# A change to a kernel

A Trainium2 kernel in raw Bass. Each change is traced through the code before it is run; then its result is given, and at the end why.

## The inputs

From the reference program:

~~~python
kernel_name = 'mk_conv_attn_hybrid_d4_conv_nchw512_r4_a5e32b'
~~~

The reference program's inputs, by name, type and shape:

~~~text
x: float32 [4, 128, 16, 16]
L0_conv_norm_gamma: float32 [128]
L0_conv_norm_beta: float32 [128]
L0_conv_wq: float32 [128, 128]
L0_conv_bq: float32 [128]
L0_conv_wk: float32 [128, 128]
L0_conv_bk: float32 [128]
L0_conv_wv: float32 [128, 128]
L0_conv_bv: float32 [128]
L0_conv_wp: float32 [128, 128]
L0_conv_bp: float32 [128]
L1_conv_squeeze_w: float32 [16, 128]
L1_conv_squeeze_b: float32 [16]
L1_conv_expand1x1_w: float32 [64, 16]
L1_conv_expand1x1_b: float32 [64]
L1_conv_expand3x3_w: float32 [64, 16, 3, 3]
L1_conv_expand3x3_b: float32 [64]
L2_attn_Wq: float32 [128, 128]
L2_attn_Wk: float32 [128, 128]
L2_attn_Wv: float32 [128, 128]
L2_attn_Wo: float32 [128, 128]
L2_ffn_weight: float32 [128, 128]
L2_ffn_bias: float32 [128]
L3_attn_W_K: float32 [8, 16, 128]
L3_attn_W_Q: float32 [8, 16, 128]
L3_attn_W_V: float32 [8, 16, 128]
L3_attn_W_O: float32 [128, 128]
L3_ffn_W_router: float32 [128, 8]
L3_ffn_W1: float32 [8, 128, 512]
L3_ffn_b1: float32 [8, 512]
L3_ffn_W2: float32 [8, 512, 128]
L3_ffn_b2: float32 [8, 128]
~~~

## The kernel

This version passes the check below. Parts that the changes do not touch are left out, as marked.

~~~python
from contextlib import ExitStack
import concourse.bass as bass
from concourse import mybir
ALU = mybir.AluOpType
ACT = mybir.ActivationFunctionType
AX = mybir.AxisListType
F32 = mybir.dt.float32
BF16 = mybir.dt.bfloat16
F32R = mybir.dt.float32r
U32 = mybir.dt.uint32
C = 128
B, HH, WW = 4, 16, 16
T = HH * WW
TT = T // 128
NT = B * TT
HEADS, HD = 8, 16
HP = 32
HG = 4
SQ = 16
PW = WW + 2
E, HID = 8, 512
HC = HID // 128
UNITS = 6
TOK = B * T
BLOCKS = 2 * E
NEG = -1e30
ROUND = 1.5 * 2.0 ** 23
WIDTHS = dict(
# ... lines 29 to 33 left out
AT = {}
# ... lines 35 to 38 left out
PACKED = _at
EARLY = AT["aq"]
GAMMA, BETA, BQ, BK, BV, BP, BSQ, BCONV = range(8)
def build(nc, x, packed, b1, b2, w1, w2, routes, out):
    with ExitStack() as ctx:
        attention_memory = ExitStack()
        def sb(name, shape, dt=F32, scope=ctx):
            return scope.enter_context(nc.sbuf_tensor(name, shape, dt))
        def each(name, shape, dt=F32, n=B, scope=ctx):
            return [sb(f"{name}{i}", shape, dt, scope) for i in range(n)]
        def sem(name):
            return ctx.enter_context(nc.semaphore(name))
        def sems(name, n=B):
            return [sem(f"{name}{i}") for i in range(n)]
        bank = [ctx.enter_context(nc.psum_tensor(f"bank{i}", [128, 512], F32)) for i in range(8)]
        two = [bank[4 * (n % 2) + 2 * (n // 2):][:2] for n in range(B)]
        lane = [bank[4 * (n % 2):][:4] for n in range(B)]
        h_bank = [lane[0][0], lane[0][1], lane[1][0], lane[1][1]]
        y_bank = lane[0][2:4]
        r_bank = lane[1][2:4]
        pk = sb("pk", [128, PACKED])
        def const(name, lo=0, hi=None):
            return pk[:, AT[name] + lo:AT[name] + (WIDTHS[name] if hi is None else hi)]
        def vec(i):
            return pk[:, AT["vecs"] + i:AT["vecs"] + i + 1]
        ident = const("ident")
        ident_bf = sb("ident_bf", [128, 128], BF16)
        masks_bf = {n: sb(f"{n}_bf", [128, 512], BF16) for n in ("band0", "band1", "causal0", "causal1")}
        neghalf = sb("neghalf", [128, B])
        bq_scaled = sb("bq_scaled", [128, 1])
        w_sum = sb("w_sum", [128, 2])
        w_mean = sb("w_mean", [128, 2])
        w_less = sb("w_less", [128, 128])
        w_eff = sb("w_eff", [128, 128])
        cmv = sb("cmv", [128, B, 2])
# ... lines 74 to 97 left out
        ht = each("ht", [128, TT, 128])
        hT = each("hT", [128, T])
        fy = each("fy", [128, TT, 128])
        fz = each("fz", [128, TT, 128])
# ... lines 102 to 118 left out
        attention_memory.close()
        hb = each("hb", [128, HC, 512], n=2)
        hhi = each("hhi", [128, HC, 512], F32R, n=2)
        hlo = each("hlo", [128, HC, 512], F32R, n=2)
        yc = each("yc", [128, 512], n=2)
        comb_b = each("comb_b", [128, TOK], n=2)
        xhi = sb("xhi", [128, TOK], F32R)
        xlo = sb("xlo", [128, TOK], F32R)
        b2s = sb("b2s", [128, E])
        b1s = each("b1s", [128, HC], n=2)
        w_raw = each("w_raw", [128, 2, HID], n=2)
        w_hi = each("w_hi", [128, 2, HID], F32R, n=2)
        w_lo = each("w_lo", [128, 2, HID], F32R, n=2)
        acc = sb("acc", [128, TOK])
        consts_in, consts2_in, bias_in, out_stored = sem("consts_in"), sem("consts2_in"), sem("bias_in"), sem("out_stored")
        x_in = sems("x_in")
# ... lines 135 to 147 left out
        ln_ve, ln_rstd, ln_h, lnT_full, lnT_ready = (
            sem(n) for n in ("ln_ve", "ln_rstd", "ln_h", "lnT_full", "lnT_ready"))
# ... lines 150 to 155 left out
        ffn_full, ffn_copied, quantized, ffn_step, x3_ready = (
            sem(n) for n in ("ffn_full", "ffn_copied", "quantized", "ffn_step", "x3_ready"))
        lg_full, lg_ready, xlo01_ready, xlo23_ready = (
            sem(n) for n in ("lg_full", "lg_ready", "xlo01_ready", "xlo23_ready"))
        gap_ready, exp_gap, comb_ready, combT_full, combT_ready, routes_stored = (
            sem(n) for n in ("gap_ready", "exp_gap", "comb_ready", "combT_full", "combT_ready", "routes_stored"))
# ... lines 162 to 164 left out
        h_full, h_ready, hlo_ready = sem("h_full"), sem("h_ready"), sem("hlo_ready")
        hhi_ready = [sem("hhi_even_ready"), sem("hhi_odd_ready")]
        y_full, yc_ready, acc_ready = sem("y_full"), sem("yc_ready"), sem("acc_ready")
        A_WQ, A_WK, A_WV, A_WO = ([const(f"{layer}{n}") for layer in "ac"] for n in "qkvo")
        A_MASK = [[masks_bf["band0"], masks_bf["band1"]], [masks_bf["causal0"], masks_bf["causal1"]]]
        PAIRS = ((0, 1), (2, 3))
        PHASES = [(a, ns) for a in range(2) for ns in PAIRS]
        NORMS = [(0, n) for n in range(B)] + [(j, n) for ns in PAIRS for j in (1, 2) for n in ns] + [
            (3, n) for n in range(B)]
        ASIDE = (None, 1, 1, 3)
        STATS_STEP, NORM_STEP, TURN_STEP, PRODUCT_STEP, NEXT_STEP = 1, 2, 3, 4, 6
        def normed(j, n):
            return NORMS.index((j, n)) + 1
        def norm_bank(j, n):
            return (two[n][0], lane[n][2], lane[n][0], lane[n][2])[j]
        def other(n):
            return (n + 2) % B
        def unit_query(u):
            return 0 if u < 2 else 1
        def unit_heads(u):
            return range(4 * u, 4 * u + 4) if u < 2 else range(2 * (u - 2), 2 * (u - 2) + 2)
        def tiles(ap):
            return ap.rearrange("q (i c) -> q i c", i=TT)
        block = ctx.enter_context(nc.Block())
        @block.sync
        def _(sp):
            for n in range(B):
                sp.dma_start(xs[n][:, :], x[n]).then_inc(x_in[n], 16)
            sp.dma_start(pk[:, EARLY:PACKED], packed[:, EARLY:PACKED]).then_inc(consts2_in, 16)
            sp.dma_start(b2s[:, :], b2).then_inc(bias_in, 16)
            def load_weights(e, s):
                sp.dma_start(w_raw[s][:, 0, :], w1[bass.ds(e, 1)].rearrange("e c h -> c (e h)")).then_inc(w1_in[s], 16)
                sp.dma_start(w_raw[s][:, 1, :].rearrange("p (j c) -> p j c", j=HC),
                             w2[bass.ds(e, 1)].rearrange("e (j p) c -> p (e j) c", p=128)).then_inc(w2_in[s], 16)
            def load_biases(e, s):
                sp.dma_start(b1s[s][:, :], b1[bass.ds(e, 1)].rearrange("e p j -> p (e j)")).then_inc(b1_in[s], 16)
            def load_routes(e, s):
                sp.dma_start(comb_b[s][:, :], routes[bass.ds(e, 1)].to_broadcast([128, TOK])).then_inc(comb_in[s], 16)
# ... lines 203 to 227 left out
            for h in range(2):
                sp.wait_ge(acc_ready, BLOCKS - 1 + h)
                for b in range(2 * h, 2 * h + 2):
                    sp.dma_start(out[b], acc[:, b * T:(b + 1) * T]).then_inc(out_stored, 16)
            sp.wait_ge(out_stored, 16 * B)
        @block.gpsimd
        def _(pool):
            G = nc.gpsimd
# ... lines 236 to 240 left out
            def power(j, n):
                pool.wait_ge(ln_ve, normed(j, n))
                G.tensor_tensor(rstd[n][:, :], ve[n][:, :], neghalf[:, 0:TT], ALU.pow).then_inc(ln_rstd, 1)
            def add_quantized(n):
                pool.wait_ge(quantized, n + 1)
                G.tensor_tensor(fz[n][:, :, :], fz[n][:, :, :], fy[n][:, :, :], ALU.subtract).then_inc(ffn_step, 1)
                pool.wait_ge(ffn_step, n + 1)
                G.tensor_tensor(fz[n][:, :, :], fz[n][:, :, :], fy[n][:, :, :], ALU.add).then_inc(ffn_step, 1)
                pool.wait_ge(ffn_step, n + 2)
                G.tensor_tensor(t[n][:, :, :], t[n][:, :, :], fz[n][:, :, :], ALU.add).then_inc(x3_ready, 1)
            def lower_tokens(n):
                cols = slice(n * T, (n + 1) * T)
                pool.wait_ge(lnT_ready, normed(3, n))
                G.tensor_tensor(xlo[:, cols], hT[n][:, :], xhi[:, cols].bitcast(F32), ALU.subtract
                                ).then_inc(xlo01_ready, 1)
            def masked_keys(a, n):
                pool.wait_ge(aqk_ready, a * B + n + 1)
                for h in range(HG, HEADS):
                    last = G.tensor_scalar(kM[n % 2][:, h, :], k[n][:, :], const("headmask", h, h + 1), 1.0,
                                           ALU.mult, ALU.mult)
                last.then_inc(kM2_ready, 1)
# ... lines 262 to 264 left out
            def lower_weights(e2, s, layer):
                pool.wait_ge((w1hi_ready, w2hi_ready)[layer], e2 + (s + 1))
                G.tensor_tensor(w_lo[s][:, layer, :], w_raw[s][:, layer, :], w_hi[s][:, layer, :].bitcast(F32),
                                ALU.subtract).then_inc((w1_ready, w2_ready)[layer], 1)
# ... lines 269 to 273 left out
            for a, ns in PHASES:
                for n in ns:
                    masked_keys(a, n)
                if (a, ns) == PHASES[0]:
                    for s in range(2):
                        for layer in range(2):
                            lower_weights(0, s, layer)
                    continue
                before = [other(n) for n in ns]
                if (a, ns) == PHASES[-1]:
                    for n in before:
                        power(3, n)
                    for n in before:
                        lower_tokens(n)
                else:
                    for n in before:
                        power(1, n)
                    add_quantized(before[0])
                    for n in before:
                        power(2, n)
            for n in PAIRS[1]:
                power(3, n)
            def add_up(e2, i):
                pool.wait_ge(yc_ready, e2 * 2 + (i + 1))
                cols = slice((i % 2) * 512, (i % 2 + 1) * 512)
                G.tensor_tensor(acc[:, cols], acc[:, cols], yc[i % 2][:, :], ALU.add).then_inc(acc_ready, 1)
            with pool.Fori(0, E // 2 - 1) as it:
                for i in range(4):
# ... lines 302 to 305 left out
                        lower_weights(it * 2 + 2, i // 2, 1)
            for i in range(4):
                add_up(E - 2, i)
        @block.scalar
        def _(act):
            act.dma_start(pk[:, 0:EARLY], packed[:, 0:EARLY]).then_inc(consts_in, 16)
            act.wait_ge(consts_in, 16)
            nc.scalar.activation(bq_scaled[:, :], vec(BQ), ACT.Copy, scale=float(C) ** -0.5).then_inc(act_pre, 1)
            act.wait_ge(act_pre, 1)
            act.wait_ge(pool_pre, 1 + 2 * B)
            def copy(dst, src, scale=1.0):
                return nc.scalar.activation(dst, src, ACT.Copy, scale=scale)
            def turned(j, n):
                act.wait_ge(lnT_full, normed(j, n))
                if j == 3:
                    copy(acc[:, n * T:(n + 1) * T], norm_bank(j, n)[:, T:2 * T])
                    copy(xhi[:, n * T:(n + 1) * T], norm_bank(j, n)[:, 0:T])
                copy(hT[n][:, :], norm_bank(j, n)[:, 0:T]).then_inc(lnT_ready, 1)
            def queries_keys(a, n):
                act.wait_ge(aqkv_full, a * B + n + 1)
                copy(q[n][:, :], lane[n][0][:, 0:T], float(HD) ** -0.5)
                copy(k[n][:, :], lane[n][0][:, T:2 * T]).then_inc(aqk_ready, 1)
            def exps(a, n, u):
                act.wait_ge(max_ready[n], a * UNITS + u + 1)
                if u >= 2:
                    act.wait_ge(pT_full[n], a * UNITS + u - 1)
                width = 128 if u < 2 else 256
                for i, h in enumerate(unit_heads(u)):
                    last = nc.scalar.activation(
                        prob[n][:, u % 2, i * width:(i + 1) * width],
                        lane[n][u % 2][:, i * width:(i + 1) * width], ACT.Exp,
                        bias=negmax[n][:, unit_query(u), h:h + 1], accum_out=sums[n][:, unit_query(u), h:h + 1])
                last.then_inc(exp_done[n], 1)
            def probs_turned(a, n, u):
                act.wait_ge(pT_full[n], a * UNITS + u + 1)
                copy(probT[n][:, u % 2, :], lane[n][2][:, :]).then_inc(pT_ready[n], 1)
            def units(a, ns, aside):
                for u in range(UNITS + 1):
                    for n in ns:
                        if aside and (u, n) in ((TURN_STEP - 1, ns[1]), (TURN_STEP, ns[0])):
                            turned(aside, other(n ^ 1))
                        if u >= 1 and (u - 1) % 2 == 1:
                            probs_turned(a, n, u - 1)
                        if u < UNITS:
                            exps(a, n, u)
            def inverse_sums_turned(a, n):
                act.wait_ge(rT_full, a * B + n + 1)
                copy(rT[n % 2][:, :], lane[n][2][:, :]).then_inc(rT_ready, 1)
            for n in range(B):
                act.wait_ge(qk_full, n + 1)
# ... lines 356 to 366 left out
            for n in range(B):
                act.wait_ge(pT0_full, n + 1)
                copy(probT[n][:, 0, :], two[n][1][:, :]).then_inc(pT0_ready, 1)
            for n in range(B):
                act.wait_ge(av0_full, n + 1)
# ... lines 372 to 387 left out
            for p, (a, ns) in enumerate(PHASES):
# ... lines 389 to 396 left out
                units(a, ns, ASIDE[p])
            for n in PAIRS[1]:
                inverse_sums_turned(1, n)
            def hidden(e2, i):
                s = i // 2
                if i % 2 == 0:
                    act.wait_ge(b1_in[s], e2 * 8 + 16)
                for j in range(HC):
                    act.wait_ge(h_full, e2 * (2 * HC) + (i * HC + j + 1))
                    nc.scalar.activation(hb[i % 2][:, j, :], h_bank[j][:, :], ACT.Relu, bias=b1s[s][:, j:j + 1]
                                         ).then_inc(h_ready, 1)
                    if j % 2 == 0:
                        nc.scalar.activation(hhi[i % 2][:, j, :], h_bank[j][:, :], ACT.Relu, bias=b1s[s][:, j:j + 1]
                                             ).then_inc(hhi_ready[0], 1)
            def turn_routes():
                act.wait_ge(combT_full, 1)
                for h in range(2):
                    last = copy(combT[:, h * 512:(h + 1) * 512], r_bank[h][0:E, :])
                last.then_inc(combT_ready, 1)
            def expert_pair(e2, first=False):
                for i in range(1 if first else 0, 4):
                    if i >= 2 or not first:
                        act.wait_ge(y_full, e2 * 2 + (i - 1))
                    hidden(e2, i)
                    if i == 1 and first:
                        turn_routes()
            hidden(0, 0)
            for n in PAIRS[1]:
                turned(3, n)
            act.wait_ge(gap_ready, 1)
            nc.scalar.activation(gap[:, :], gap[:, :], ACT.Exp).then_inc(exp_gap, 1)
            expert_pair(0, first=True)
            with act.Fori(1, E // 2) as it:
                expert_pair(it * 2)
        @block.tensor
        def _(pe):
            mm = nc.tensor.matmul
            def group_stats(j):
                pe.wait_ge(cs_ready, j + 1)
                mm(two[0][1][:, 0:2 * B], const("group"), cmv[:, :, :], start=True, stop=True).then_inc(gs_ready, 1)
            def turn(j, n):
                pe.wait_ge(ln_h, normed(j, n))
                for i in range(TT):
                    last = nc.tensor.transpose(norm_bank(j, n)[:, i * 128:(i + 1) * 128], ht[n][:, i, :], ident)
                    if j == 3:
                        last = nc.tensor.transpose(norm_bank(j, n)[:, T + i * 128:T + (i + 1) * 128], t[n][:, i, :],
                                                   ident)
                last.then_inc(lnT_full, 1)
            def product(j, n):
                pe.wait_ge(lnT_ready, normed(j, n))
                for i in range(TT):
                    if j == 1:
                        last = mm(lane[n][2][:, T + i * 128:T + (i + 1) * 128], hT[n][:, i * 128:(i + 1) * 128],
                                  w_eff[:, :], start=True, stop=True)
                    else:
                        last = mm(lane[n][2][:, i * E:(i + 1) * E], hT[n][:, i * 128:(i + 1) * 128],
                                  const("router"), start=True, stop=True)
                last.then_inc(ffn_full if j == 1 else lg_full, 1)
            def project(a, n):
                pe.wait_ge(lnT_ready, normed(2 * a, n))
                mm(lane[n][0][:, 0:T], A_WQ[a], hT[n][:, :], start=True, stop=True)
                mm(lane[n][0][:, T:2 * T], A_WK[a], hT[n][:, :], start=True, stop=True)
                for i in range(TT):
                    last = mm(lane[n][1][:, i * 128:(i + 1) * 128], hT[n][:, i * 128:(i + 1) * 128], A_WV[a],
                              start=True, stop=True)
                last.then_inc(aqkv_full, 1)
            def scores(a, n, u):
                if u == 0:
                    pe.wait_ge(kM_ready, a * B + n + 1)
                    pe.wait_ge(av_ready, a * B + n + 1)
                if u == 1:
                    pe.wait_ge(kM2_ready, a * B + n + 1)
                if u >= 2:
                    pe.wait_ge(exp_done[n], a * UNITS + u - 1)
                width = 128 if u < 2 else 256
                i, heads = unit_query(u), unit_heads(u)
                dst = lane[n][u % 2]
                mm(dst[:, :], ident_bf[:, :], A_MASK[a][i][:, :], start=True, stop=False, skip_group_check=True)
                mm(dst[:, :], q[n][:, i * 128:(i + 1) * 128], kM[n % 2][:, heads[0]:heads[-1] + 1, 0:width],
                   start=False, stop=True, skip_group_check=True).then_inc(s_full[n], 1)
            def turn_probs(a, n, u, aside):
                pe.wait_ge(exp_done[n], a * UNITS + u + 1)
                if u > 0:
                    pe.wait_ge(pT_ready[n], a * UNITS + u)
                elif (a, n // 2) == (0, 0):
                    pe.wait_ge(lnT_ready, normed(0, other(n)))
                else:
                    pe.wait_ge(t_ready, a * B + n - 1)
                if aside and u + 1 == TURN_STEP:
                    pe.wait_ge(lnT_ready, normed(aside, other(n)))
                if aside and u + 1 == PRODUCT_STEP:
                    pe.wait_ge(ffn_copied if aside == 1 else lg_ready, other(n) + 1)
                for i in range(4):
                    last = nc.tensor.transpose(lane[n][2][:, i * 128:(i + 1) * 128],
                                               prob[n][:, u % 2, i * 128:(i + 1) * 128], ident)
                last.then_inc(pT_full[n], 1)
            def mix(a, n, u):
                pe.wait_ge(pT_ready[n], a * UNITS + u + 1)
                key_tiles = 1 if u < 2 else 2
                for kt in range(key_tiles):
                    for i, h in enumerate(unit_heads(u)):
                        g, r = divmod(h, HG)
                        col = (2 * g + unit_query(u)) * 128
                        at = (i * key_tiles + kt) * 128
                        last = mm(lane[n][3][HP * r:HP * r + HP, col:col + 128], vh[n][:, kt, h, :],
                                  probT[n][:, u % 2, at:at + 128],
                                  start=(kt == 0), stop=(kt == key_tiles - 1), tile_position=(0, HP * r))
                if u == UNITS - 1:
                    last.then_inc(av_full, 1)
            def turn_inverse_sums(a, n):
                pe.wait_ge(rb_ready, a * B + n + 1)
                for g in range(2):
                    for i in range(TT):
                        col = (2 * g + i) * 128
                        last = nc.tensor.transpose(
                            lane[n][2][:, col:col + 128],
                            rb[n % 2][:, i, HG * g:HG * g + HG, :].rearrange("q h d -> q (h d)"), ident)
                last.then_inc(rT_full, 1)
            def project_out(a, n):
                pe.wait_ge(attn_ready, a * B + n + 1)
                for i in range(TT):
                    for g in range(2):
                        last = mm(lane[n][2][:, i * 128:(i + 1) * 128], attnT[n % 2][:, 2 * g + i, :],
                                  A_WO[a][:, g * 128:(g + 1) * 128], start=(g == 0), stop=(g == 1))
                last.then_inc(wo_full, 1)
# ... lines 522 to 542 left out
            for n in range(B):
                pe.wait_ge(hn_ready, n + 1)
                mm(two[n][0][:, 0:T], const("wq"), hn[n][:, :], start=True, stop=True)
                mm(two[n][0][:, T:2 * T], const("wk"), hn[n][:, :], start=True, stop=True).then_inc(qk_full, 1)
                for i in range(TT):
                    last = mm(two[n][1][:, i * 128:(i + 1) * 128], hn[n][:, i * 128:(i + 1) * 128], const("wv"),
# ... lines 549 to 565 left out
            for n in range(B):
                pe.wait_ge(pT0_ready, n + 1)
                for kt in range(TT):
                    last = mm(two[n][0][:, 0:T], v0[n][:, kt * 128:(kt + 1) * 128],
                              probT[n][:, 0, kt * T:(kt + 1) * T], start=(kt == 0), stop=(kt == TT - 1))
                last.then_inc(av0_full, 1)
            for n in range(B):
                pe.wait_ge(at0_ready, n + 1)
                mm(two[n][0][:, 0:T], const("wp"), at0[n][:, :], start=True, stop=True).then_inc(proj0_full, 1)
            group_stats(1)
            for n in range(B):
                pe.wait_ge(hn_ready, B + n + 1)
                mm(two[n][1][0:96, 0:T], const("squeeze"), hn[n][:, :], start=True, stop=True).then_inc(sq_full, 1)
            pe.wait_ge(w_sums_ready, 1)
            mm(two[0][0][:, 0:2], const("mean"), w_sum[:, :], start=True, stop=True).then_inc(w_means_ready, 1)
            pe.wait_ge(w_mean_read, 1)
            for n in range(B):
                pe.wait_ge(spad_ready, n + 1)
                for dy in range(3):
                    last = mm(two[n][0][:, 0:T], const("conv")[0:96, dy * 128:(dy + 1) * 128],
                              spad[n][:, dy:dy + HH, 1:1 + WW], start=(dy == 0), stop=(dy == 2))
                last.then_inc(conv_full, 1)
# ... lines 588 to 597 left out
            for p, (a, ns) in enumerate(PHASES):
# ... lines 599 to 607 left out
                for u in range(1, UNITS + 2):
                    unit_step(a, ns, u, ASIDE[p], PHASES[p - 1][0] if p else None)
            for n in PAIRS[1]:
                turn_inverse_sums(1, n)
            def hidden(e2, i, first=False):
                s, h = divmod(i, 2)
                cols = slice(h * 512, (h + 1) * 512)
                if h == 0:
                    pe.wait_ge(w1_ready, e2 + (s + 1))
                for j in range(HC):
                    if not first:
                        pe.wait_ge(h_ready, e2 * (2 * HC) + (i * HC + j + 1 - HC))
                        if j % 2 == 0:
                            pe.wait_ge(hhi_ready[0], e2 * HC + (2 * i - 2 + j // 2 + 1))
                    chunk = slice(j * 128, (j + 1) * 128)
                    mm(h_bank[j][:, :], w_hi[s][:, 0, chunk], xhi[:, cols], start=True, stop=False)
                    mm(h_bank[j][:, :], w_hi[s][:, 0, chunk], xlo[:, cols], start=False, stop=False)
                    mm(h_bank[j][:, :], w_lo[s][:, 0, chunk], xhi[:, cols], start=False, stop=True).then_inc(h_full, 1)
            def down(e2, i, first):
                s, h = divmod(i, 2)
                if i >= 2 or not first:
                    pe.wait_ge(yc_ready, e2 * 2 + (i - 1))
                if h == 0:
                    pe.wait_ge(w2_ready, e2 + (s + 1))
                for j in range(HC):
                    chunk = slice(j * 128, (j + 1) * 128)
                    pe.wait_ge(hhi_ready[j % 2], e2 * HC + (2 * i + j // 2 + 1))
                    mm(y_bank[i % 2][:, :], w_hi[s][:, 1, chunk], hhi[i % 2][:, j, :], start=(j == 0), stop=False)
                    mm(y_bank[i % 2][:, :], w_lo[s][:, 1, chunk], hhi[i % 2][:, j, :], start=False, stop=False)
                    pe.wait_ge(hlo_ready, e2 * (2 * HC) + (i * HC + j + 1))
                    last = mm(y_bank[i % 2][:, :], w_hi[s][:, 1, chunk], hlo[i % 2][:, j, :],
                              start=False, stop=(j == HC - 1))
                last.then_inc(y_full, 1)
            pe.wait_ge(xlo01_ready, 2)
            hidden(0, 0, first=True)
            for n in PAIRS[1]:
                project_out(1, n)
            for n in PAIRS[1]:
                turn(3, n)
            for n in PAIRS[1]:
                product(3, n)
            pe.wait_ge(xlo23_ready, 2)
            def turn_routes():
                pe.wait_ge(comb_ready, 1)
                for i in range(NT):
                    last = nc.tensor.transpose(r_bank[i // 4][0:E, (i % 4) * 128:(i % 4 + 1) * 128], comb[:, i, :], ident)
                last.then_inc(combT_full, 1)
            def expert_pair(e2, first=False, final=False):
                for i in range(4):
                    if i < 3:
                        hidden(e2, i + 1)
                    elif not final:
                        hidden(e2 + 2, 0)
                    if i == 0 and first:
                        turn_routes()
                        pe.wait_ge(lg_ready, B)
                    down(e2, i, first)
            expert_pair(0, first=True)
            with pe.Fori(1, E // 2 - 1) as it:
                expert_pair(it * 2)
            expert_pair(E - 2, final=True)
        @block.vector
        def _(dve):
            V = nc.vector
            count = [0]
            def step(ins):
                count[0] += 1
                ins.then_inc(dve_step, 1)
                dve.wait_ge(dve_step, count[0])
            def mark(ins):
                count[0] += 1
                ins.then_inc(dve_step, 1)
                return count[0]
            def channel_stats(j, src):
                done = {}
                for n in range(B):
                    if j == 0:
                        dve.wait_ge(x_in[n], 16)
                    done[n] = mark(V.bn_stats(stats[n][:, 0, :], src[n][:, :]))
                for n in range(B):
                    dve.wait_ge(dve_step, done[n])
                    done[n] = mark(V.bn_aggr(cmv[:, n, :], stats[n][:, 0, :]))
                dve.wait_ge(dve_step, done[B - 1])
                step(V.tensor_tensor(csq[:, :], cmv[:, :, 0], cmv[:, :, 0], ALU.mult))
                V.tensor_tensor(cmv[:, :, 1], cmv[:, :, 1], csq[:, :], ALU.add).then_inc(cs_ready, 1)
            def group_variance(j, eps):
                dve.wait_ge(gs_ready, j + 1)
                step(V.tensor_copy(gmv[:, :, :], two[0][1][:, 0:2 * B].rearrange("c (n s) -> c n s", n=B)))
                step(V.tensor_tensor(gsq[:, :], gmv[:, :, 0], gmv[:, :, 0], ALU.mult))
                V.scalar_tensor_tensor(gve[:, :], gmv[:, :, 1], eps, gsq[:, :], ALU.add, ALU.subtract
                                       ).then_inc(ve_ready, 1)
            def norm_variance(ns):
                done = {}
                for n in ns:
                    for i in range(TT):
                        last = V.bn_stats(stats[n][:, i, :], t[n][:, i, :])
                    done[n] = mark(last)
                for n in ns:
                    dve.wait_ge(dve_step, done[n])
                    for i in range(TT):
                        last = V.bn_aggr(mv[n][:, i, :], stats[n][:, i, :])
                    done[n] = mark(last)
                for n in ns:
                    dve.wait_ge(dve_step, done[n])
                    V.tensor_scalar(ve[n][:, :], mv[n][:, :, 1], 1e-5, None, ALU.add).then_inc(ln_ve, 1)
            def norm(j, n):
                dve.wait_ge(ln_rstd, normed(j, n))
                for i in range(TT):
                    last = V.tensor_scalar(ht[n][:, i, :], t[n][:, i, :], mv[n][:, i, 0:1], rstd[n][:, i:i + 1],
                                           ALU.subtract, ALU.mult)
                last.then_inc(ln_h, 1)
            def keys_values(a, n):
                dve.wait_ge(aqkv_full, a * B + n + 1)
                V.tensor_copy(vh[n][:, :, :, 0:HD],
                              lane[n][1][:, 0:T].rearrange("k (t h d) -> k t h d", t=TT, h=HEADS)).then_inc(av_ready, 1)
                dve.wait_ge(aqk_ready, a * B + n + 1)
                for h in range(HG):
                    last = V.tensor_scalar(kM[n % 2][:, h, :], k[n][:, :], const("headmask", h, h + 1), None, ALU.mult)
                last.then_inc(kM_ready, 1)
            def largest(a, n, u):
                dve.wait_ge(s_full[n], a * UNITS + u + 1)
                heads = unit_heads(u)
                V.tensor_reduce(negmax[n][:, unit_query(u), heads[0]:heads[-1] + 1],
                                lane[n][u % 2][:, :].rearrange("q (h k) -> q h k", h=len(heads)),
                                AX.X, ALU.max, negate=True).then_inc(max_ready[n], 1)
            def units(a, ns, aside, a_before):
                before = [other(n) for n in ns]
                for u in range(UNITS + 1):
                    if u == 1 and a_before is not None:
                        for n in ns:
                            largest(a, n, u)
                        for n in before:
                            add_attention(a_before, n)
                    for n in ns:
                        if u == NORM_STEP and aside:
                            norm(aside, other(n))
                        if u == PRODUCT_STEP and aside == 1:
                            dve.wait_ge(ffn_full, other(n) + 1)
                            V.tensor_tensor(fy[other(n)][:, :, :], tiles(lane[n][2][:, T:2 * T]), tiles(const("fb")),
                                            ALU.add).then_inc(ffn_copied, 1)
                        if u == PRODUCT_STEP and aside == 3:
                            logits(other(n))
                        if u < UNITS and not (u == 1 and a_before is not None):
                            largest(a, n, u)
                        if u >= 1 and (u - 1) % 2 == 0:
                            dve.wait_ge(pT_full[n], a * UNITS + u)
                            V.tensor_copy(probT[n][:, (u - 1) % 2, :], lane[n][2][:, :]).then_inc(pT_ready[n], 1)
                    if u == STATS_STEP and aside:
                        norm_variance(before)
                    if u == PRODUCT_STEP and aside == 1:
                        quantize(before)
                    if u == NEXT_STEP - 1 and aside == 1:
                        add_quantized(before[1])
                    if u == NEXT_STEP and aside == 1:
                        dve.wait_ge(x3_ready, before[0] // 2 + 1)
                        norm_variance(before)
            def inverse_sums(a, n):
                dve.wait_ge(exp_done[n], (a + 1) * UNITS)
                step(V.reciprocal(rinv[n][:, :, :], sums[n][:, :, :]))
                V.tensor_copy(rb[n % 2][:, :, :, :], rinv[n][:, :, :].unsqueeze(3).to_broadcast([128, TT, HEADS, HP])
                              ).then_inc(rb_ready, 1)
            def normalize(a, n):
                dve.wait_ge(rT_ready, a * B + n + 1)
                dve.wait_ge(av_full, a * B + n + 1)
                V.tensor_tensor(attnT[n % 2][:, :, :], lane[n][3][:, :].rearrange("d (n q) -> d n q", n=HG),
                                rT[n % 2][:, :].rearrange("d (n q) -> d n q", n=HG), ALU.mult).then_inc(attn_ready, 1)
            def add_attention(a, n):
                dve.wait_ge(wo_full, a * B + n + 1)
                V.tensor_tensor(t[n][:, :, :], tiles(lane[n][2][:, 0:T]), t[n][:, :, :], ALU.add).then_inc(t_ready, 1)
                dve.wait_ge(t_ready, a * B + n + 1)
            def quantize(ns):
                for n in ns:
                    dve.wait_ge(ffn_copied, n + 1)
                    done[n] = mark(V.tensor_scalar(fz[n][:, :, :], fy[n][:, :, :], -1.0, 1.0, ALU.max, ALU.min))
                for n in ns:
                    dve.wait_ge(dve_step, done[n])
                    done[n] = mark(V.tensor_scalar(fz[n][:, :, :], fz[n][:, :, :], 7.0, ROUND, ALU.mult, ALU.add))
                for n in ns:
                    dve.wait_ge(dve_step, done[n])
                    V.tensor_scalar(fz[n][:, :, :], fz[n][:, :, :], ROUND, 1.0 / 7.0,
                                    ALU.subtract, ALU.mult).then_inc(quantized, 1)
            def add_quantized(n):
                dve.wait_ge(quantized, n + 1)
                step(V.tensor_tensor(fz[n][:, :, :], fz[n][:, :, :], fy[n][:, :, :], ALU.subtract))
                step(V.tensor_tensor(fz[n][:, :, :], fz[n][:, :, :], fy[n][:, :, :], ALU.add))
                step(V.tensor_tensor(t[n][:, :, :], t[n][:, :, :], fz[n][:, :, :], ALU.add))
            def logits(n):
                dve.wait_ge(lg_full, n + 1)
                V.tensor_copy(lg[:, n * TT:(n + 1) * TT, :],
                              lane[n][2][:, 0:TT * E].rearrange("q (i e) -> q i e", i=TT)).then_inc(lg_ready, 1)
            channel_stats(0, xs)
            group_variance(0, 1e-6)
            dve.wait_ge(consts_in, 16)
            dve.wait_ge(rstd_ready, 1)
            done = {}
            for n in range(B):
                done[n] = mark(V.tensor_tensor(ga[:, n:n + 1], grstd[:, n:n + 1], vec(GAMMA), ALU.mult))
            for n in range(B):
                dve.wait_ge(dve_step, done[n])
                done[n] = mark(V.scalar_tensor_tensor(gb[:, n:n + 1], gmv[:, n, 0:1], ga[:, n:n + 1], vec(BETA),
                                                      ALU.mult, ALU.subtract))
            for n in range(B):
                dve.wait_ge(dve_step, done[n])
                V.tensor_scalar(hn[n][:, :], xs[n][:, :], ga[:, n:n + 1], gb[:, n:n + 1],
                                ALU.mult, ALU.subtract).then_inc(hn_ready, 1)
# ... lines 813 to 815 left out
            for n in range(B):
                dve.wait_ge(s0_full, n + 1)
                V.tensor_reduce(negmax[n][:, 0, 0:TT], two[n][0][:, :].rearrange("q (i k) -> q i k", i=TT),
                                AX.X, ALU.max, negate=True).then_inc(max0_ready, 1)
            for n in range(B):
                dve.wait_ge(exp0_done, n + 1)
# ... lines 822 to 838 left out
            V.tensor_reduce(w_sum[:, 0:1], const("fw"), AX.X, ALU.add)
            V.tensor_reduce(w_sum[:, 1:2], const("fw"), AX.X, ALU.add, apply_absolute_value=True
                            ).then_inc(w_sums_ready, 1)
            dve.wait_ge(w_means_ready, 1)
# ... lines 843 to 866 left out
            for p, (a, ns) in enumerate(PHASES):
# ... lines 868 to 875 left out
                if p:
                    for n in ns:
                        normalize(PHASES[p - 1][0], other(n))
                units(a, ns, ASIDE[p], PHASES[p - 1][0] if p else None)
            def split_hidden(e2, i, first=False, chunks=range(HC)):
                if i >= 2 or not first:
                    dve.wait_ge(y_full, e2 * 2 + (i - 1))
                for j in chunks:
                    dve.wait_ge(h_ready, e2 * (2 * HC) + (i * HC + j + 1))
                    if j % 2 == 1:
                        V.tensor_copy(hhi[i % 2][:, j, :], hb[i % 2][:, j, :]).then_inc(hhi_ready[1], 1)
                    dve.wait_ge(hhi_ready[j % 2], e2 * HC + (2 * i + j // 2 + 1))
                    V.tensor_tensor(hlo[i % 2][:, j, :], hb[i % 2][:, j, :], hhi[i % 2][:, j, :].bitcast(F32),
                                    ALU.subtract).then_inc(hlo_ready, 1)
            for n in PAIRS[1]:
                inverse_sums(1, n)
            for n in PAIRS[1]:
                normalize(1, n)
            for n in PAIRS[1]:
                add_attention(1, n)
            norm_variance(PAIRS[1])
            for n in PAIRS[1]:
                norm(3, n)
            split_hidden(0, 0, first=True, chunks=range(HC // 2))
            for n in PAIRS[1]:
                cols = slice(n * T, (n + 1) * T)
                dve.wait_ge(lnT_ready, normed(3, n))
                V.tensor_tensor(xlo[:, cols], hT[n][:, :], xhi[:, cols].bitcast(F32), ALU.subtract
                                ).then_inc(xlo23_ready, 1)
            for n in PAIRS[1]:
                logits(n)
            dve.wait_ge(lg_ready, B)
            for i in range(NT):
                last = V.max(top[:, i, :], lg[:, i, :])
            step(last)
            V.tensor_tensor(gap[:, :], top[:, :, 1], top[:, :, 0], ALU.subtract).then_inc(gap_ready, 1)
            for i in range(NT):
                last = V.max_index(topi[:, i, :], top[:, i, :], lg[:, i, :])
            step(last)
            step(V.tensor_copy(topf[:, :, :], topi[:, :, 0:2]))
            dve.wait_ge(exp_gap, 1)
            step(V.tensor_scalar(den[:, :], gap[:, :], 1.0, None, ALU.add))
            step(V.reciprocal(gate[:, :, 0], den[:, :]))
            step(V.tensor_tensor(gate[:, :, 1], gap[:, :], gate[:, :, 0], ALU.mult))
            def wide(ap):
                return ap.unsqueeze(2).to_broadcast([128, NT, E])
            iota = const("iota").unsqueeze(1).to_broadcast([128, NT, E])
            V.tensor_tensor(comb[:, :, :], iota, wide(topf[:, :, 0]), ALU.is_equal)
            step(V.tensor_tensor(oneh[:, :, :], iota, wide(topf[:, :, 1]), ALU.is_equal))
            V.tensor_tensor(comb[:, :, :], comb[:, :, :], wide(gate[:, :, 0]), ALU.mult)
            step(V.tensor_tensor(oneh[:, :, :], oneh[:, :, :], wide(gate[:, :, 1]), ALU.mult))
            V.tensor_tensor(comb[:, :, :], comb[:, :, :], oneh[:, :, :], ALU.add).then_inc(comb_ready, 1)
            split_hidden(0, 0, first=True, chunks=range(HC // 2, HC))
            def upper_weights(e2, s, layer):
                dve.wait_ge((w1_in, w2_in)[layer][s], e2 * 8 + 16)
                V.tensor_copy(w_hi[s][:, layer, :], w_raw[s][:, layer, :]).then_inc((w1hi_ready, w2hi_ready)[layer], 1)
            def weigh(e2, i, first):
                s, h = divmod(i, 2)
                dve.wait_ge(y_full, e2 * 2 + i + 1)
                if h == 0:
                    dve.wait_ge(comb_in[s], e2 * 8 + 16)
                if i >= 2 or not first:
                    dve.wait_ge(acc_ready, e2 * 2 + (i - 1))
                V.scalar_tensor_tensor(yc[i % 2][:, :], y_bank[i % 2][:, :], b2s[:, bass.ds(e2 + s, 1)],
                                       comb_b[s][:, h * 512:(h + 1) * 512], ALU.add, ALU.mult).then_inc(yc_ready, 1)
            def expert_pair(e2, first=False, final=False):
                for i in range(4):
                    s = i // 2
                    if i < 3:
                        split_hidden(e2, i + 1, first)
                    elif not final:
                        split_hidden(e2 + 2, 0)
                    if i % 2 == 0 and not final:
                        upper_weights(e2 + 2, s, 0)
                    if first and i == 0:
                        continue
                    if first and i == 1:
                        weigh(e2, 0, first)
                    weigh(e2, i, first)
                    if i % 2 == 1 and not final:
                        upper_weights(e2 + 2, s, 1)
            dve.wait_ge(bias_in, 16)
            expert_pair(0, first=True)
            with dve.Fori(1, E // 2 - 1) as it:
                expert_pair(it * 2)
            expert_pair(E - 2, final=True)
def kernel(**inputs):
    import numpy as np
# ... lines 964 to 967 left out
    def padded_rows(w):
        r = np.zeros((2, HG, HP, 128), f32)
        r[:, :, 0:HD] = w.reshape(2, HG, HD, 128)
        return r.reshape(2, 128, 128).transpose(1, 0, 2).reshape(128, 256)
    vecs = np.zeros((128, 8), f32)
    for i, n in ((GAMMA, "norm_gamma"), (BETA, "norm_beta"), (BQ, "bq"), (BK, "bk"), (BV, "bv"), (BP, "bp")):
# ... lines 974 to 986 left out
    def mask(valid, times):
        return np.tile(np.where(valid, 0.0, NEG).astype(f32), (1, times))
# ... lines 989 to 991 left out
    parts = dict(
# ... lines 993 to 997 left out
        fw=a["L2_ffn_weight"], fb=np.tile(a["L2_ffn_bias"][None, :], (128, 2)), mean=np.full((128, 128), 1.0 / C / C, f32),
# ... lines 999 to 1002 left out
        iota=np.tile(np.arange(8, dtype=f32)[None, :], (128, 1)),
# ... lines 1004 to 1013 left out
    ins = [nc.dram_tensor(n, v.shape, F32, kind="ExternalInput").ap() for n, v in arrays.items()]
    out = nc.dram_tensor("out", (B, C, T), F32, kind="ExternalOutput").ap()
    routes = nc.dram_tensor("routes", (E, TOK), F32, kind="Internal").ap()
# ... lines 1017 to 1020 left out
~~~

## The check

Each version is built for the chip and then run in the instruction-level simulator with its race detector on. The run must end, and the outputs must be finite and agree with the reference within bounds. A version can fail by a data race, a semaphore race, a deadlock, NaN or inf, wrong values, a read of memory that it has not written, or a refusal by the build. The simulator fills memory that was never written with NaN and refuses most reads of bytes that still belong to an earlier tile. The race detector takes semaphore waits and drains, with what follows from them, as order. Queue order serves between TensorE's matmuls and transposes, except in the row-tile case below; on another engine it does not order a compute instruction's write after an earlier compute instruction's read, whatever the distance. It also counts as data races, when nothing orders them, two engines on one PSUM bank and 32-partition quadrant, reads included; two matmuls from different row tiles of one tiling mode into one bank and quadrant; and two Pool instructions in which different Q7 cores both read or both write the same 16 partitions, the cores being counted from each operand's start partition. A wait on an engine's compute instruction covers its earlier compute instructions. Most reads of SBUF or PSUM bytes last written under another tensor's name are refused, padding included.

## Change 1, to the kernel above

~~~diff
--- before.py
+++ after.py
@@ -54,8 +54,8 @@
         two = [bank[4 * (n % 2) + 2 * (n // 2):][:2] for n in range(B)]
         lane = [bank[4 * (n % 2):][:4] for n in range(B)]
         h_bank = [lane[0][0], lane[0][1], lane[1][0], lane[1][1]]
-        y_bank = lane[0][2:4]
-        r_bank = lane[1][2:4]
+        y_bank = [lane[0][3], lane[1][3]]
+        r_bank = [lane[0][2], lane[1][2]]
         pk = sb("pk", [128, PACKED])
         def const(name, lo=0, hi=None):
             return pk[:, AT[name] + lo:AT[name] + (WIDTHS[name] if hi is None else hi)]
@@ -318,8 +318,9 @@
             def turned(j, n):
                 act.wait_ge(lnT_full, normed(j, n))
                 if j == 3:
+                    copy(xhi[:, n * T:(n + 1) * T], norm_bank(j, n)[:, 0:T])
+                if j == 3 and n not in PAIRS[1]:
                     copy(acc[:, n * T:(n + 1) * T], norm_bank(j, n)[:, T:2 * T])
-                    copy(xhi[:, n * T:(n + 1) * T], norm_bank(j, n)[:, 0:T])
                 copy(hT[n][:, :], norm_bank(j, n)[:, 0:T]).then_inc(lnT_ready, 1)
             def queries_keys(a, n):
                 act.wait_ge(aqkv_full, a * B + n + 1)
@@ -423,6 +424,8 @@
             hidden(0, 0)
             for n in PAIRS[1]:
                 turned(3, n)
+            for n in PAIRS[1]:
+                copy(acc[:, n * T:(n + 1) * T], norm_bank(3, n)[:, T:2 * T])
             act.wait_ge(gap_ready, 1)
             nc.scalar.activation(gap[:, :], gap[:, :], ACT.Exp).then_inc(exp_gap, 1)
             expert_pair(0, first=True)
@@ -623,13 +626,13 @@
                     mm(h_bank[j][:, :], w_hi[s][:, 0, chunk], xhi[:, cols], start=True, stop=False)
                     mm(h_bank[j][:, :], w_hi[s][:, 0, chunk], xlo[:, cols], start=False, stop=False)
                     mm(h_bank[j][:, :], w_lo[s][:, 0, chunk], xhi[:, cols], start=False, stop=True).then_inc(h_full, 1)
-            def down(e2, i, first):
+            def down(e2, i, first, chunks=range(HC)):
                 s, h = divmod(i, 2)
                 if i >= 2 or not first:
                     pe.wait_ge(yc_ready, e2 * 2 + (i - 1))
                 if h == 0:
                     pe.wait_ge(w2_ready, e2 + (s + 1))
-                for j in range(HC):
+                for j in chunks:
                     chunk = slice(j * 128, (j + 1) * 128)
                     pe.wait_ge(hhi_ready[j % 2], e2 * HC + (2 * i + j // 2 + 1))
                     mm(y_bank[i % 2][:, :], w_hi[s][:, 1, chunk], hhi[i % 2][:, j, :], start=(j == 0), stop=False)
@@ -637,15 +640,18 @@
                     pe.wait_ge(hlo_ready, e2 * (2 * HC) + (i * HC + j + 1))
                     last = mm(y_bank[i % 2][:, :], w_hi[s][:, 1, chunk], hlo[i % 2][:, j, :],
                               start=False, stop=(j == HC - 1))
-                last.then_inc(y_full, 1)
+                if chunks[-1] == HC - 1:
+                    last.then_inc(y_full, 1)
             pe.wait_ge(xlo01_ready, 2)
             hidden(0, 0, first=True)
             for n in PAIRS[1]:
                 project_out(1, n)
+            down(0, 0, first=True, chunks=range(HC // 2))
             for n in PAIRS[1]:
                 turn(3, n)
             for n in PAIRS[1]:
                 product(3, n)
+            down(0, 0, first=True, chunks=range(HC // 2, HC))
             pe.wait_ge(xlo23_ready, 2)
             def turn_routes():
                 pe.wait_ge(comb_ready, 1)
@@ -660,7 +666,7 @@
                         hidden(e2 + 2, 0)
                     if i == 0 and first:
                         turn_routes()
-                        pe.wait_ge(lg_ready, B)
+                        continue
                     down(e2, i, first)
             expert_pair(0, first=True)
             with pe.Fori(1, E // 2 - 1) as it:
@@ -891,12 +897,13 @@
                 inverse_sums(1, n)
             for n in PAIRS[1]:
                 normalize(1, n)
+            split_hidden(0, 0, first=True, chunks=range(HC // 2))
             for n in PAIRS[1]:
                 add_attention(1, n)
             norm_variance(PAIRS[1])
             for n in PAIRS[1]:
                 norm(3, n)
-            split_hidden(0, 0, first=True, chunks=range(HC // 2))
+            split_hidden(0, 0, first=True, chunks=range(HC // 2, HC))
             for n in PAIRS[1]:
                 cols = slice(n * T, (n + 1) * T)
                 dve.wait_ge(lnT_ready, normed(3, n))
@@ -925,7 +932,6 @@
             V.tensor_tensor(comb[:, :, :], comb[:, :, :], wide(gate[:, :, 0]), ALU.mult)
             step(V.tensor_tensor(oneh[:, :, :], oneh[:, :, :], wide(gate[:, :, 1]), ALU.mult))
             V.tensor_tensor(comb[:, :, :], comb[:, :, :], oneh[:, :, :], ALU.add).then_inc(comb_ready, 1)
-            split_hidden(0, 0, first=True, chunks=range(HC // 2, HC))
             def upper_weights(e2, s, layer):
                 dve.wait_ge((w1_in, w2_in)[layer][s], e2 * 8 + 16)
                 V.tensor_copy(w_hi[s][:, layer, :], w_raw[s][:, layer, :]).then_inc((w1hi_ready, w2hi_ready)[layer], 1)
~~~

### Trace

1. The hunks in order.
- y_bank moves from banks 2,3 to banks 3,7. r_bank moves from banks 6,7 to banks 2,6. (lane[0] is banks 0 to 3, lane[1] is banks 4 to 7, and h_bank is 0,1,4,5.)
- ACT `turned`: for j == 3 the xhi copy comes first, and the acc copy stays there only for images 0 and 1.
- ACT after `turned(3, n)` for n = 2,3: two acc copies from `norm_bank(3, n)[:, T:2 * T]`, with no semaphore of their own.
- PE `down` gets `chunks`, and y_full rises only after the last chunk.
- PE prologue: half of down(0,0) goes after project_out and the other half after product(3, n).
- PE expert_pair: down(0,0) is skipped, and `pe.wait_ge(lg_ready, B)` is removed.
- DVE: the first half of split_hidden(0,0) moves ahead of add_attention, the second half goes after norm(3, n), and the late second half is removed.

2. Banks 3 and 7 as y_bank: who used them last? `mix` writes lane[n][3], which is bank 3 for n = 2 and bank 7 for n = 3. DVE `normalize(1, n)` reads it and increments attn_ready. `project_out(1, n)` waits `attn_ready >= a * B + n + 1`, which is 7 and 8. down(0,0) follows on the PE queue and writes bank 3 after attn_ready 8, so both normalize reads are complete. The wait in project_out closes this, for bank 7 in down(0,1) as well.

3. Does the first half of down(0,0) deadlock?
- PE has issued hidden(0,0) with four h_full increments, then project_out, then it waits w2_ready >= 1, hhi_ready[0] >= 1, hlo_ready >= 1, hhi_ready[1] >= 1 and hlo_ready >= 2.
- Pool raises w2_ready in its first phase.
- ACT hidden(0,0) precedes `turned(3, 2)` and needs only h_full and b1_in.
- DVE runs split_hidden(0,0) chunks 0 and 1 straight after normalize, needing h_ready 1 and 2, ACT's hhi_ready[0] and its own hhi_ready[1]. It does not wait for wo_full before that. project_out has the normalize results it needs.

All the waits are met.

4. The second half. DVE goes through add_attention (wo_full 7, 8, raised by project_out before the down half), norm_variance, and norm(3, n) with Pool's power(3, n). Then split chunks 2 and 3 give hlo_ready 3 and 4 and hhi_ready[1] = 2. PE goes through turn(3, n), product(3, n), then chunks 2 and 3. The increments total 4 on hlo_ready and 2 on each hhi_ready, as before. y_full rises once for i = 0, since `continue` skips the second down. The counts stay consistent.

5. Accumulation in bank 3 stays open across turn and product. Those write lane[2][2] and lane[3][2], banks 2 and 6. By the Trainium skill's PSUM page, `first_mm` clears only the bank containing its output, so bank 3's partial sum survives. The first chunk has start=True and the later chunks have start=False. That is sound.

6. The removed `pe.wait_ge(lg_ready, B)`: it put down's write of old bank 2 after the logits reads, which the wait on comb_ready in turn_routes ahead of it already did. DVE raises comb_ready after `dve.wait_ge(lg_ready, B)` and after exp_gap, so the logits reads and the ACT work before the exp come earlier. The write of banks 2 and 6 there is ordered. ACT reads r_bank after combT_full.

7. The moved acc copies: which bank, and what else touches it?
- `norm_bank(3, 2)` is lane[2][2] = bank 2, and `norm_bank(3, 3)` is lane[3][2] = bank 6. The copies read columns 256 to 511 over all 128 partitions.
- ACT order is now: turned(3,2) does xhi, then hT with `.then_inc(lnT_ready, 1)`, bringing it to 15. NORMS has 4 + 8 + 4 entries, so normed(3,2) = 15 and normed(3,3) = 16. turned(3,3) then brings it to 16. After that come acc copy 2 (bank 2) and acc copy 3 (bank 6).
- PE `product(3, 2)` has `pe.wait_ge(lnT_ready, normed(j, n))`, so 15, and then writes `lane[n][2][:, i * E:(i + 1) * E]`, bank 2 columns 0 to 15, on all four quadrants. product(3,3) waits 16 and writes bank 6.

8. Is there any order between product(3, n) and acc copy n? Before the change the acc copy preceded the hT copy that carries the lnT_ready increment, so the wait covered it. Now the acc copies come after both increments, and a wait on 15 or 16 covers only earlier ACT instructions. The other direction needs ACT to wait for lg_full or for something after product. ACT's next wait, `act.wait_ge(gap_ready, 1)`, stands after the copies. Nothing on the printed path orders the pair. The columns differ (0 to 15 against 256 to 511), but the PSUM page says collisions go by bank × quadrant, disjoint columns included, and the check counts them as data races. This is a finding.

9. DVE has the same exposure. `logits(n)` waits lg_full and reads lane[n][2] columns 0 to 15. lg_full comes from product, and neither it nor DVE's earlier lnT_ready waits cover the acc copies. So an ACT read and a DVE read share banks 2 and 6 unordered, which the rule also counts.

10. Remaining places.
- Would acc itself be safe for Pool? ACT's copies precede the exp that raises exp_gap. DVE waits exp_gap before weigh raises yc_ready, and add_up waits yc_ready. That is ordered.
- The xhi copy moved ahead in `turned` still precedes lnT_ready, so lower_tokens and DVE's xlo see it.
- For images 0 and 1 the acc copy still sits before the increment.

11. Values would probably still be right, because product's start clears bits and not data. The conflict in step 8 does not depend on timing luck for an order-based detector: product(3,2) and product(3,3) against ACT's acc copies in banks 2 and 6 have no ordering wait either way. No deadlock was found and no earlier fault is visible. The forecast is a data race on a PSUM bank.

Verdict before the run: it fails with a data race (chance of passing: 3 in 100).

### Result

The version failed with a data race.

~~~text
PsumBankConflict: PSUM bank conflict (core 0): PE WRITE(bank2) and the earlier Activation READ(bank2) both use PSUM bank 2, partitions 0-31, and nothing orders them: the earlier instruction is Activation instruction #247 and engine PE is only synchronized with Activation instructions through #244.
Prior Instruction I-730 : ACT Activation out=[dt.float32@acc_set+512:[[1024, 128], [1, 256]]] in=[dt.float32@bank2_set+256:[[512, 128], [1, 256]], 0, 1, 0] func=ActivationFunctionType.Copy 
Current Instruction I-1915 :  PE Matmult wait:S[lnT_ready]>=15 out=[dt.float32@bank2_set:[[512, 128], [1, 8]]] in=[dt.float32@pk_set+5104:[[5120, 128], [1, 8]], dt.float32@hT2_set:[[256, 128], [1, 128]]] start_tensor_calc=True stop_tensor_calc=True tile_size=(128, 128) tile_position=(0, 0) 
~~~

## Trying a fix

Step 8 found this, and step 9 its DVE side: PE's write is `product(3, 2)` waiting `lnT_ready>=15`; the bank2 read is the moved acc copy. Image 3 repeats it in bank 6. A wait on `lg_ready` before each copy covers both product and logits.

~~~diff
--- before.py
+++ after.py
@@ -426,4 +426,5 @@
                 turned(3, n)
             for n in PAIRS[1]:
+                act.wait_ge(lg_ready, n + 1)
                 copy(acc[:, n * T:(n + 1) * T], norm_bank(3, n)[:, T:2 * T])
             act.wait_ge(gap_ready, 1)
~~~

`lg_ready` 3 and 4 follow DVE's logits reads, which follow `lg_full` and so the products. Both lnT_ready increments precede the waits, so no cycle forms. The copies still precede the exp, and through exp_gap and comb_ready the reuse of banks 2 and 6 by turn_routes. Logits 3 may increment during the wait for 3, but it follows the counted increments. Main remaining risk: a later fault, such as reused attention memory on left-out lines. Chance of passing: 90 in 100.

The patched version passed the check.

The passing run confirms that the two waits order the pairs in banks 2 and 6 and that no deadlock follows; the patched version was not run on a chip. It cures the fault and keeps the earlier lnT_ready increments. It puts each acc copy behind its image's product and logits, which may not go unordered with it while they use the same bank and quadrants. The copies could also stand between `act.wait_ge(gap_ready, 1)` and the exp, since DVE raises `gap_ready` after `dve.wait_ge(lg_ready, B)`; this was not run. Behind the exp, `exp_gap` would no longer cover them against turn_routes in banks 2 and 6. What memory the FFN tensors share with the attention tensors is on left-out lines, so for DVE's earlier writes of `hlo` and `hhi` only the passing run speaks.

## Why change 1 failed

The rule that decides is in the check's statement: two engines on one PSUM bank and 32-partition quadrant need an order, reads included. Before the change the acc copy stood ahead of the hT copy in `turned`, so the wait on lnT_ready covered it. The Trainium skill's PSUM page agrees for the chip: unordered accesses that overlap in time can collide even at disjoint columns, and colliding reads mostly return wrong data.

The trace in hindsight. Step 8 decided it, after step 7 placed the copies behind both increments.

Step 11's "Values would probably still be right" is unsupported for a chip: if the accesses overlap in time, the acc copy can read wrong data, whatever `start` clears.

Step 3 rests partly on left-out lines, since the first w2hi_ready increments that Pool needs before raising w2_ready are not printed; the passing run settles that no deadlock arises there.

Step 9's second conflict, the DVE logits read against the ACT copies, is real by the same rule and not named by the message. In the patched version the wait on lg_ready orders it as well; a wait on lg_full alone would have left it open.

To carry over. When a PSUM read is moved behind the instruction that carries its semaphore increment, list each access by another engine to that bank and quadrant, and check that waits still order it before or after the moved read, even where the columns are disjoint.
